# A change to a kernel

A Trainium2 kernel in raw Bass. Each change is traced through the code before it is run; then its result is given, and at the end why.

## The inputs

From the reference program:

~~~python
kernel_name = 'mk_flamingo_gated_d2_seqx_r4_393e32'
~~~

The reference program's inputs, by name, type and shape:

~~~text
x: float32 [2, 512, 256]
ctx_1024: float32 [2, 1024, 256]
mask_BxS2_ff1: float32 [2, 1024]
mask_BxS2_ik0: int32 [2, 1024]
g_xattn: float32 [2]
g_ffn: float32 [2]
L0_xattn_cos: float32 [1024, 32]
L0_xattn_sin: float32 [1024, 32]
L0_xattn_ln_lat_g: float32 [256]
L0_xattn_ln_lat_b: float32 [256]
L0_xattn_ln_ctx_g: float32 [256]
L0_xattn_ln_ctx_b: float32 [256]
L0_xattn_Wq: float32 [256, 1024]
L0_xattn_Wkv: float32 [256, 2048]
L0_xattn_Wo: float32 [1024, 256]
L0_xattn_bo: float32 [256]
L0_ffn_clip_x: float32 [1]
L0_ffn_clip_down: float32 [1]
L0_ffn_w_gate: float32 [704, 256]
L0_ffn_w_up: float32 [704, 256]
L0_ffn_w_down: float32 [256, 704]
L1_xattn_Wq: float32 [256, 256]
L1_xattn_bq: float32 [256]
L1_xattn_Wk: float32 [256, 256]
L1_xattn_bk: float32 [256]
L1_xattn_Wv: float32 [256, 256]
L1_xattn_bv: float32 [256]
L1_xattn_Wo: float32 [256, 256]
L1_xattn_bo: float32 [256]
L1_ffn_kernel: float32 [256, 256]
L1_ffn_bias: float32 [256]
L1_ffn_a: float32 [256, 16]
L1_ffn_b: float32 [16, 256]
~~~

## The kernel

This version passes the check below. Parts that the changes do not touch are left out, as marked.

~~~python
from contextlib import ExitStack
import concourse.bass as bass
from concourse import mybir
F32 = mybir.dt.float32
F32R = mybir.dt.float32r
BF16 = mybir.dt.bfloat16
I32 = mybir.dt.int32
ALU = mybir.AluOpType
ACT = mybir.ActivationFunctionType
AX = mybir.AxisListType
ABSMAX = bass.bass_isa.ReduceOp.absmax
P = 128
D = 256
KC = D // P
NB = 2
S = 512
SK = 1024
QT = S // P
KT = SK // P
NT = NB * QT
CT = NB * KT
TOK = NB * S
CTOK = NB * SK
H0 = 16
DH0 = 64
INNER = H0 * DH0
PAIRS = H0 // 2
# ... lines 28 to 30 left out
FF = 704
FT = -(-FF // P)
# ... lines 33 to 40 left out
def f32(ap):
    return ap.bitcast(F32)
class Steps:
    def __init__(self, engine, semaphore):
        self.engine, self.semaphore, self.count = engine, semaphore, 0
# ... lines 46 to 58 left out
def allocate(nc, ctx, tag):
    def sb(name, shape, dt=F32):
        return ctx.enter_context(nc.sbuf_tensor(f"{tag}_{name}", shape, dt))
    def ps(name, shape, dt=F32):
        return ctx.enter_context(nc.psum_tensor(f"{tag}_{name}", shape, dt))
    def sem(name):
        return ctx.enter_context(nc.semaphore(f"{tag}_{name}"))
# ... lines 66 to 68 left out
        last = steps.step(dve.bn_stats(stats[:, t, :], x[:, t, :]))
    steps.done(last)
    for t in range(tiles):
        last = steps.step(dve.bn_aggr(mv[:, t, :], stats[:, t, :]))
# ... lines 73 to 77 left out
        last = steps.step(dve.tensor_scalar(y[:, t, :], x[:, t, :], mv[:, t, 0:1], rstd[:, t:t + 1],
                                            ALU.subtract, ALU.mult))
    steps.done(last)
def prepare(nc, A, K):
    with ExitStack() as ctx:
        sb, ps, sem = allocate(nc, ctx, "prep")
# ... lines 84 to 89 left out
        w_rows = sb("w_rows", [P, 2, KC, D])
# ... lines 91 to 98 left out
        values = sb("values", [P, 3, S])
# ... lines 100 to 106 left out
        tr = [ps(f"tr{i}", [P, S]) for i in range(4)]
# ... lines 108 to 111 left out
        s_rows = sem("rows")
        s_tr, s_evac, s_split = sem("tr"), sem("evac"), sem("split")
# ... lines 114 to 117 left out
        chunks = ([("cos", h) for h in range(2)] + [("sin", h) for h in range(2)]
                  + [("w", m) for m in range(2)]
                  + [("raw", (k, c)) for k in range(KC) for c in range(CT // 4)]
                  + [("ctx", (k, c)) for k in range(KC) for c in range(CT // 4)]
                  + [("lat", (k, c)) for k in range(KC) for c in range(NT // 4)])
# ... lines 123 to 131 left out
        block = ctx.enter_context(nc.Block())
# ... lines 133 to 157 left out
        def _(act):
# ... lines 159 to 178 left out
            for c, (kind, index) in enumerate(chunks):
# ... lines 180 to 190 left out
                else:
# ... lines 192 to 194 left out
                    act.activation(destination(kind, index)[0], tr[c % 4][:, :], ACT.Identity,
                                   bias=ln_b[:, i, k:k + 1], scale=ln_g[:, i, k:k + 1]).then_inc(s_evac, 1)
# ... lines 197 to 204 left out
        @block.gpsimd
        def _(pool):
            pool.memset(K["ident"][:, :], 0.0).then_inc(s_ident0, 1)
            pool.memset(K["ones"][:, :], 1.0)
            pool.wait_ge(s_ident0, 1)
            pool.affine_select(out=K["ident"][:, :], in_=K["ident"][:, :], compare_op=ALU.not_equal, fill=1.0,
                               base=0, pattern=[[-1, P]], channel_multiplier=1).then_inc(s_ident, 1)
        @block.vector
        def _(dve):
            steps = Steps(dve, s_dve)
            dve.wait_ge(s_load["rot"], 32)
            for q in range(4):
                steps.step(dve.tensor_copy(rot_quad[:, 0, :, q, :], rot_rows[:, 0]))
                last = steps.step(dve.tensor_scalar(rot_quad[:, 1, :, q, :], rot_rows[:, 1],
                                                    1.0 if q % 2 == 0 else -1.0, None, ALU.mult))
            steps.done(last)
            dve.sem_inc(s_rows, 1)
            dve.wait_ge(s_load["ctx"], 32)
            layer_norm_statistics(dve, None, steps, ctx_rows, CT, stats, mv, rstd, s_var, s_std)
            dve.wait_ge(s_std, 1)
            layer_norm_rows(dve, steps, ctx_rows, ctx_norm, CT, mv, rstd)
            dve.sem_inc(s_rows, 1)
            dve.wait_ge(s_load["x"], 32)
            for n, (src, dst) in enumerate(((K["x"], x_norm), (x_norm, x_norm))):
                layer_norm_statistics(dve, None, steps, src, NT, stats, mv, rstd, s_var, s_std)
                dve.wait_ge(s_std, n + 2)
                layer_norm_rows(dve, steps, src, dst, NT, mv, rstd)
            dve.sem_inc(s_rows, 1)
            dve.wait_ge(s_load["mask"], 32)
            steps.step(dve.tensor_scalar(bias[:, :], verse[:, :], 0.0, VERSE_BIAS, ALU.is_gt, ALU.mult))
# ... lines 235 to 238 left out
            dve.tensor_tensor(bias_lo, bias[:, :], f32(bias_hi), ALU.subtract).then_inc(s_bias, 1)
            for c, (kind, index) in enumerate(chunks):
                if kind not in split_kinds:
                    continue
                slot, hi, lo = destination(kind, index)
                dve.wait_ge(s_evac, c + 1)
                steps.link(dve.tensor_copy(hi, slot))
                dve.tensor_tensor(lo, slot, f32(hi), ALU.subtract).then_inc(s_split, 1)
# ... lines 247 to 255 left out
            for j in range(CT // 2):
                dve.wait_ge(s_vmm, j + 1)
                for i in range(2):
                    last = dve.tensor_tensor(K["v1"][:, 2 * j + i, :], tr[2 + j % 2][:, i * D:(i + 1) * D],
# ... lines 260 to 262 left out
        def _(pe):
            pe.wait_ge(s_ident, 1)
            for c, (kind, index) in enumerate(chunks):
# ... lines 266 to 273 left out
                for i in range(4):
                    if kind in ("cos", "sin"):
                        src = rot_quad[:, 0 if kind == "cos" else 1, 4 * index + i].rearrange("p q d -> p (q d)")
                    elif kind == "w":
                        src = w_rows[:, index, i % 2, (i // 2) * P:(i // 2 + 1) * P]
                    else:
                        k, g = index
                        rows = {"raw": ctx_rows, "ctx": ctx_norm, "lat": x_norm}[kind]
                        src = rows[:, 4 * g + i, k * P:(k + 1) * P]
# ... lines 283 to 302 left out
def attend_rotary(nc, A, K):
    with ExitStack() as ctx:
        sb, ps, sem = allocate(nc, ctx, "rot")
        w_rows = sb("w_rows", [P, KC, 3, P])
        w_hi = sb("w_hi", [P, KC, 2, P], F32R)
        w_lo = sb("w_lo", [P, KC, 2, P], F32R)
        w_v = sb("w_v", [P, KC, P])
        keys = [[sb(f"keys{b}{h}", [P, SK], F32R) for h in range(2)] for b in range(2)]
        q_hi = [[sb(f"q_hi{b}{h}", [P, S], F32R) for h in range(2)] for b in range(2)]
        q_lo = [[sb(f"q_lo{b}{h}", [P, S], F32R) for h in range(2)] for b in range(2)]
        values = [sb(f"values{b}", [P, KT, P]) for b in range(2)]
# ... lines 314 to 319 stand in the diff
        k_hi = sb("k_hi", [P, SK], F32R)
        k_lo = sb("k_lo", [P, SK], F32R)
# ... lines 322 to 352 stand in the diff
                cols = bass.ts(pair, P)
# ... lines 354 to 360 stand in the diff
                    for src, dst in ((qs_hi, q_hi), (qs_lo, q_lo)):
# ... lines 362 to 389 stand in the diff
        def _(pe):
# ... lines 391 to 413 stand in the diff
                        at = b * SK + ((chunk - 3) * 4 + t) * P
                        for k in range(KC):
                            mm = pe.matmul(out[:, t * P:(t + 1) * P], K["ctxT"][:, k, at:at + P], w_v[:, k, :],
                                           start=k == 0, stop=k == KC - 1)
                mm.then_inc(s_proj, 1)
            def score(n, b, kt):
                u = KT * n + kt
                pe.wait_ge(s_exp, u + 1)
                for h in range(2):
                    k_tile = keys[b][h][:, kt * P:(kt + 1) * P]
                    out = scores[kt % 2][:, h * S:(h + 1) * S]
                    pe.matmul(out, k_tile, q_hi[b][h][:, :], start=True, stop=False)
                    mm = pe.matmul(out, k_tile, q_lo[b][h][:, :], start=False, stop=True)
# ... lines 427 to 578 stand in the diff
                    u = KT * n + kt
# ... lines 580 to 670 stand in the diff
            for t in range(NT):
                dve.wait_ge(s_mm, t + 1)
                if t >= 2:
                    dve.wait_ge(s_out, t - 1)
                dve.tensor_tensor(part[:, t % 2, :], mm_ps[t % 2][:, :], bo[:, :], ALU.add).then_inc(s_part, 1)
                dve.wait_ge(s_part, t + 1)
                dve.scalar_tensor_tensor(out=K["x"][:, t, :], in0=part[:, t % 2, :], scalar=K["gates"][:, 0:1],
                                         in1=K["x"][:, t, :], op0=ALU.mult, op1=ALU.add).then_inc(s_out, 1)
def feed_quantised(nc, A, K):
    with ExitStack() as ctx:
        sb, ps, sem = allocate(nc, ctx, "ffq")
        w_rows = [sb("gate_rows", [P, FT, D]), sb("up_rows", [P, FT, D]), sb("down_rows", [P, KC, FF])]
# ... lines 683 to 705 left out
        part = sb("part", [P, 2, D])
        tr = [ps(f"tr{i}", [P, 2 * S], BF16) for i in range(2)]
        gu = [[ps(f"gu{i}{j}", [P, S]) for j in range(2)] for i in range(2)]
        mm_ps = [ps(f"mm{i}", [P, D]) for i in range(2)]
        s_w = [sem(f"w{i}") for i in range(3)]
        s_dve, s_var, s_std = sem("dve"), sem("var"), sem("std")
        s_wint, s_xint, s_hint = sem("wint"), sem("xint"), sem("hint")
        s_tr, s_evac, s_diag, s_bcast = sem("tr"), sem("evac"), sem("diag"), sem("bcast")
# ... lines 714 to 716 left out
        s_mm, s_part, s_out, s_zero = sem("mm"), sem("part"), sem("out"), sem("zero")
# ... lines 718 to 721 left out
        chunks = w_chunks + x_chunks
        def rows_of(t):
            return P if t < FT - 1 else FLAST
        block = ctx.enter_context(nc.Block())
        @block.sync
        def _(sp):
            for i, w in enumerate((A["w_gate"], A["w_up"])):
                sp.dma_start(w_rows[i][:, 0:FT - 1, :], w[0:(FT - 1) * P, :].rearrange("(t p) d -> p t d", p=P)) \
                    .then_inc(s_w[i], 16)
                sp.dma_start(w_rows[i][0:FLAST, FT - 1, :], w[(FT - 1) * P:FF, :]).then_inc(s_w[i], 16)
            sp.dma_start(w_rows[2][:, :, :], A["w_down"].rearrange("(o p) i -> p o i", p=P)).then_inc(s_w[2], 16)
        @block.gpsimd
        def _(pool):
            for i, part in enumerate((w_rows[0][FLAST:P, FT - 1, :], w_rows[1][FLAST:P, FT - 1, :],
                                      hidden[FLAST:P, FT - 1, :], h_max[:, :, :], w_int[2][:, :, FF:FT * P])):
                pool.memset(part, 0.0).then_inc(s_zero, 1)
                pool.wait_ge(s_zero, i + 1)
            for n, dst in enumerate((XMAX, HMAX)):
                pool.wait_ge(s_amax, n + 1)
                pool.partition_all_reduce(small[:, dst:dst + 1], small[:, 8 + n:9 + n], P, ABSMAX).then_inc(s_all, 1)
# ... lines 742 to 778 left out
            steps.link(dve.tensor_copy(ident_bf[:, :], K["ident"][:, :]))
# ... lines 780 to 795 left out
                dve.tensor_scalar(diag[:, o, :], K["ident"][:, :], w_scale[:, 2, o:o + 1], None, ALU.mult) \
# ... lines 797 to 904 left out
        sb, ps, sem = allocate(nc, ctx, "q2")
        x_norm = sb("x_norm", [P, NT, D])
        x_t = sb("x_t", [P, KC, TOK])
        w_rows = sb("w_rows", [P, KC, D])
# ... lines 909 to 916 left out
        tr = [ps(f"tr{i}", [P, S]) for i in range(4)]
        mm_ps = [ps(f"mm{i}", [P, S]) for i in range(2)]
        s_w, s_dve, s_var, s_std, s_rows = sem("w"), sem("dve"), sem("var"), sem("std"), sem("rows")
        s_tr, s_evac, s_mm, s_q, s_split, s_out = sem("tr"), sem("evac"), sem("mm"), sem("q"), sem("split"), sem("out")
        chunks = [("w", 0)] + [("x", (k, b)) for b in range(NB) for k in range(KC)]
        block = ctx.enter_context(nc.Block())
        @block.sync
        def _(sp):
            sp.dma_start(w_rows[:, :, :], A["wq1"].rearrange("(o p) i -> p o i", p=P)).then_inc(s_w, 16)
            sp.dma_start(bq[:, :], A["bq1"].rearrange("(k p) -> p k", p=P), allow_slow_non_contiguous=True).then_inc(s_w, 16)
            for j in range(KC * NB):
                b, o = j // KC, j % KC
                sp.wait_ge(s_split, j + 1)
                for part, dram in ((q_hi, K["queries_hi"]), (q_lo, K["queries_lo"])):
                    sp.dma_start(dram[o * P:(o + 1) * P, b * S:(b + 1) * S], f32(part[:, j, :])).then_inc(s_out, 16)
            sp.wait_ge(s_out, 32 * KC * NB)
# ... lines 933 to 959 left out
        def _(act):
            act.wait_ge(s_var, 1)
            act.activation(rstd[:, :], rstd[:, :], ACT.Sqrt).then_inc(s_std, 1)
            for c, (kind, index) in enumerate(chunks):
                act.wait_ge(s_tr, c + 1)
                if kind == "w":
                    dst = w_t[:, :, :].rearrange("p k o -> p (k o)")
                else:
                    k, b = index
                    dst = x_t[:, k, b * S:(b + 1) * S]
                act.activation(dst, tr[c % 4][:, :], ACT.Copy).then_inc(s_evac, 1)
# ... lines 971 to 988 left out
def attend_masked(nc, A, K):
    SMALL = 96
    HALVES = 2 * QT * 4
    AHEAD = 4
    with ExitStack() as ctx:
        sb, ps, sem = allocate(nc, ctx, "msk")
        keys = [sb(f"keys{b}", [P, 4, SK], F32R) for b in range(2)]
        queries = [sb(f"queries{b}", [P, 4, S], F32R) for b in range(2)]
        max_queries = [sb(f"max_queries{b}", [SMALL, 4, S], F32R) for b in range(2)]
        values = [sb(f"values{b}", [P, KT, 4, 2, DH1]) for b in range(2)]
        probs = [sb(f"probs{i}", [P, 2 * S]) for i in range(4)]
# ... lines 1000 to 1003 left out
        out_t = sb("out_t", [P, S])
        rden = sb("rden", [P, QT, 4])
        scores = [ps(f"scores{i}", [P, 2 * S]) for i in range(2)]
        half_ps = [ps(f"half{i}", [P, S]) for i in range(2)]
        acc = ps("acc", [P, S])
        aux = ps("aux", [P, S])
# ... lines 1010 to 1014 left out
            sem("half"), sem("red"), sem("max"), sem("neg_hi"), sem("neg"), sem("turn_max"), sem("neg_t"),
            sem("negdma"))
        s_scores, s_exp, s_av, s_values = sem("scores"), sem("exp"), sem("av"), sem("values")
        s_out_t, s_turned, s_rden, s_norm = sem("out_t"), sem("turned"), sem("rden"), sem("norm")
        parts = (("keys_hi", "queries_hi"), ("keys_hi", "queries_lo"), ("keys_lo", "queries_hi"),
                 ("keys_lo", "queries_lo"))
        block = ctx.enter_context(nc.Block())
# ... lines 1022 to 1087 left out
            def attend(n, b, kt):
                pe.wait_ge(s_exp, 16 * n + 2 * kt + 2 + 2)
                for h in range(4):
                    mm = pe.matmul(acc[32 * h:32 * h + 32, :],
                                   values[b][:, kt, h, :, :].rearrange("p a d -> p (a d)"),
                                   probs[(2 * kt + h // 2) % 4][:, (h % 2) * S:(h % 2 + 1) * S],
                                   start=kt == 0, stop=kt == KT - 1)
                mm.then_inc(s_av, 1)
# ... lines 1096 to 1182 left out
            def section(quad, b, more):
                n = 2 * quad + b
                if more:
                    stage_values(quad + b, 1 - b, 8 * n + 2)
# ... lines 1187 to 1211 left out
            def normalise(n, quad, b):
                dve.wait_ge(s_turned, n + 2)
                dve.wait_ge(s_norm, n + 1)
                turned = aux[:, :].rearrange("p (t h c) -> p t h c", t=QT, h=4)
                dve.reciprocal(rden[:, :, :], turned[:, :, :, DH1]).then_inc(s_rden, 1)
                dve.wait_ge(s_rden, n + 1)
                for qt in range(QT):
                    last = dve.tensor_tensor(
                        K["attn_rows"][:, b * QT + qt, :].rearrange("p (g h d) -> p g h d", h=4, d=DH1)[:, quad],
                        turned[:, qt, :, 0:DH1], rden[:, qt, :].unsqueeze(2).to_broadcast([P, 4, DH1]), ALU.mult)
                last.then_inc(s_norm, 1)
            def section(quad, b, more):
                n = 2 * quad + b
                if more:
                    for j in range(HALVES):
                        reduce_half(n + 1, j)
                    negate_max(n + 1)
                normalise(n, quad, b)
            each_section(dve, section)
def finish(nc, A, K):
    with ExitStack() as ctx:
        sb, ps, sem = allocate(nc, ctx, "fin")
        w_rows = sb("w_rows", [P, KC, D])
        w_t = sb("w_t", [P, KC, D])
        rows_t = sb("rows_t", [P, KC, TOK])
        bo = sb("bo", [P, D])
# ... lines 1238 to 1242 left out
        part = sb("part", [P, 2, D])
# ... lines 1244 to 1250 left out
        tr = [ps(f"tr{i}", [P, S]) for i in range(4)]
        mm_ps = [ps(f"mm{i}", [P, D]) for i in range(2)]
        low = [ps(f"low{i}", [RANK, S]) for i in range(2)]
        s_w, s_kern, s_load, s_dve, s_var, s_std, s_rows = (
            sem("w"), sem("kern"), sem("load"), sem("dve"), sem("var"), sem("std"), sem("rows"))
        s_tr, s_evac, s_mm, s_part, s_out = sem("tr"), sem("evac"), sem("mm"), sem("part"), sem("out")
        s_low, s_low_t, s_amax, s_all, s_wint, s_store = (
            sem("low"), sem("low_t"), sem("amax"), sem("all"), sem("wint"), sem("store"))
        chunks = [("w", (0, 0))] + [("attn", (k, b)) for b in range(NB) for k in range(KC)] \
            + [("x", (k, b)) for b in range(NB) for k in range(KC)]
        block = ctx.enter_context(nc.Block())
        @block.sync
        def _(sp):
            sp.dma_start(w_rows[:, :, :], A["wo1"].rearrange("(o p) i -> p o i", p=P)).then_inc(s_w, 16)
            sp.dma_start(kern[:, :, :], A["kern"].rearrange("(k p) n -> p k n", p=P)).then_inc(s_kern, 16)
            sp.dma_start(bo[:, :], A["bo1"].partition_broadcast(P)).then_inc(s_load, 16)
            sp.dma_start(ff_bias[:, :], A["ff_bias"].partition_broadcast(P)).then_inc(s_load, 16)
            sp.dma_start(lora_a[:, :, :], A["lora_a"].rearrange("(k p) n -> p k n", p=P)).then_inc(s_load, 16)
            sp.dma_start(lora_b[:, :], A["lora_b"]).then_inc(s_load, 16)
            for t in range(NT):
                sp.wait_ge(s_out, NT + t + 1)
                sp.dma_start(A["out"][t // QT, (t % QT) * P:(t % QT + 1) * P, :], y[:, t, :]).then_inc(s_store, 16)
            sp.wait_ge(s_store, 16 * NT)
        @block.gpsimd
        def _(pool):
            pool.wait_ge(s_amax, 1)
            pool.partition_all_reduce(small[:, 1:2], small[:, 0:1], P, ABSMAX).then_inc(s_all, 1)
        @block.tensor
        def _(pe):
            def turn(c):
                kind, (k, b) = chunks[c]
                if c >= 4:
                    pe.wait_ge(s_evac, c - 3)
                for i in range(4):
                    if kind == "w":
                        src = w_rows[:, i % 2, (i // 2) * P:(i // 2 + 1) * P]
                    else:
                        src = (K["attn_rows"] if kind == "attn" else x_norm)[:, b * QT + i, k * P:(k + 1) * P]
                    mm = pe.transpose(tr[c % 4][:, i * P:(i + 1) * P], src, K["ident"][:, :])
                mm.then_inc(s_tr, 1)
# ... lines 1291 to 1321 left out
        def _(act):
            def evacuate(c):
                kind, (k, b) = chunks[c]
                act.wait_ge(s_tr, c + 1)
                if kind == "w":
                    dst = w_t[:, :, :].rearrange("p k o -> p (k o)")
                else:
                    dst = (rows_t if kind == "attn" else x_t)[:, k, b * S:(b + 1) * S]
# ... lines 1330 to 1340 left out
        def _(dve):
# ... lines 1342 to 1352 left out
            dve.sem_inc(s_wint, 1)
            dve.wait_ge(s_load, 64)
            def residual(t, bias, gate, dst):
                j = t if gate == 1 else NT + t
                dve.wait_ge(s_mm, j + 1)
                if j >= 2:
                    dve.wait_ge(s_out, j - 1)
                dve.tensor_tensor(part[:, t % 2, :], mm_ps[t % 2][:, :], bias[:, :], ALU.add).then_inc(s_part, 1)
                dve.wait_ge(s_part, j + 1)
                dve.scalar_tensor_tensor(out=dst[:, t, :], in0=part[:, t % 2, :], scalar=K["gates"][:, gate:gate + 1],
                                         in1=K["x"][:, t, :], op0=ALU.mult, op1=ALU.add).then_inc(s_out, 1)
            for t in range(NT):
                residual(t, bo, 1, K["x"])
            dve.wait_ge(s_out, NT)
# ... lines 1367 to 1369 left out
            dve.sem_inc(s_rows, 1)
            for t in range(NT):
                residual(t, ff_bias, 3, y)
def gated_cross_attention(nc, A):
    with ExitStack() as ctx:
        K = {}
        for name, shape, dt in (("x", [P, NT, D], F32), ("gates", [P, 4], F32), ("clips", [P, 2], F32),
# ... lines 1377 to 1383 stand in the diff
                                    ("latT_hi", [P, KC, TOK], F32R), ("latT_lo", [P, KC, TOK], F32R),
                                    ("cosT", [P, SK], F32), ("sinT", [P, SK], F32)):
                K[name] = first.enter_context(nc.sbuf_tensor(f"first_{name}", shape, dt))
            prepare(nc, A, K)
# ... lines 1388 to 1391 left out
        with nc.sbuf_tensor("kept_attn_rows", [P, NT, D], F32) as attn_rows:
# ... lines 1393 to 1419 left out
~~~

## The check

Each version is built for the chip and then run in the instruction-level simulator with its race detector on. The run must end, and the outputs must be finite and agree with the reference within bounds. A version can fail by a data race, a semaphore race, a deadlock, NaN or inf, wrong values, a read of memory that it has not written, or a refusal by the build. The simulator fills memory that was never written with NaN and refuses most reads of bytes that still belong to an earlier tile.

## Change 1, to the kernel above

~~~diff
--- before.py
+++ after.py
@@ -314,6 +314,7 @@
         probs = [sb(f"probs{i}", [P, 2 * S]) for i in range(4)]
         sum_first = sb("sum_first", [P, 2 * S])
         sum_last = sb("sum_last", [P, 2 * S])
+        swapped = sb("swapped", [P, 2, S])
         rot_a = sb("rot_a", [P, S])
         rot_b = sb("rot_b", [P, S])
         rot_k = sb("rot_k", [P, 2, S])
@@ -322,31 +323,36 @@
         qs_hi = sb("qs_hi", [P, S], F32R)
         qs_lo = sb("qs_lo", [P, S], F32R)
         out_t = sb("out_t", [P, S])
-        rden = sb("rden", [P, QT * 2])
-        out_rows = [sb(f"out_rows{b}", [P, QT, P]) for b in range(2)]
+        rden = sb("rden", [P, S])
+        out_n = [sb(f"out_n{b}", [P, S]) for b in range(2)]
         scores = [ps(f"scores{i}", [P, 2 * S]) for i in range(2)]
         proj = [ps(f"proj{i}", [P, S]) for i in range(2)]
         acc = ps("acc", [P, S])
-        aux = ps("aux", [P, S])
-        s_w, s_wsplit = sem("w"), sem("wsplit")
+        den = ps("den", [P, S])
+        s_w, s_wsplit_hi, s_wsplit = sem("w"), sem("wsplit_hi"), sem("wsplit")
         s_proj = sem("proj")
-        s_qhi, s_rotk, s_khi = sem("qhi"), sem("rotk"), sem("khi")
-        s_proj_dve, s_proj_act = sem("proj_dve"), sem("proj_act")
-        s_rot = sem("rot")
-        s_qs, s_ks = sem("qs"), sem("ks")
-        s_qdma, s_kdma = sem("qdma"), sem("kdma")
+        s_swap, s_turn_a, s_turn, s_rotk, s_khi = sem("swap"), sem("turn_a"), sem("turn"), sem("rotk"), sem("khi")
+        s_qhi, s_qs, s_ks = sem("qhi"), sem("qs"), sem("ks")
+        s_values = sem("values")
+        s_qdma, s_kdma = sem("qdma"), [sem(f"kdma{c}") for c in range(2)]
         s_scores, s_exp, s_clip = sem("scores"), sem("exp"), sem("clip")
         s_sum_first, s_sum_last, s_av = sem("sum_first"), sem("sum_last"), sem("av")
-        s_out_t, s_den, s_rden, s_turned, s_norm = sem("out_t"), sem("den"), sem("rden"), sem("turned"), sem("norm")
+        s_out_t, s_den, s_rden, s_norm = sem("out_t"), sem("den"), sem("rden"), sem("norm")
         s_store = [sem(f"store{b}") for b in range(NB)]
-        s_wsplit_hi = sem("wsplit_hi")
+        SUMS = 5
         block = ctx.enter_context(nc.Block())
         def each_section(engine, section):
-            with engine.Fori(0, PAIRS - 1) as pair:
+            for b in range(NB):
+                section(0, b, True)
+            with engine.Fori(1, PAIRS - 1) as pair:
                 for b in range(NB):
                     section(pair, b, True)
             for b in range(NB):
                 section(PAIRS - 1, b, b == 0)
+        def is_first(pair, b):
+            return isinstance(pair, int) and pair == 0 and b == 0
+        def is_last_pair(pair):
+            return isinstance(pair, int) and pair == PAIRS - 1
         @block.sync
         def _(sp):
             def load_weights(pair):
@@ -354,7 +360,7 @@
                 for m, w in enumerate((A["wq"], A["wkv"][:, 0:INNER], A["wkv"][:, INNER:2 * INNER])):
                     sp.dma_start(w_rows[:, :, m, :], w.rearrange("(k p) n -> p k n", p=P)[:, :, cols]) \
                         .then_inc(s_w, 16)
-            def spread(n, parity):
+            def spread_queries(n, parity):
                 sp.wait_ge(s_qs, n + 1)
                 for h in range(2):
                     rows = slice(h * DH0, (h + 1) * DH0)
@@ -362,28 +368,38 @@
                         for half in range(2):
                             sp.dma_start(f32(dst[parity][h][half * DH0:(half + 1) * DH0, :]), f32(src[rows, :])) \
                                 .then_inc(s_qdma, 16)
-                sp.wait_ge(s_ks, 2 * n + 2)
+            def spread_keys(n, parity, c):
+                pos = slice(c * S, (c + 1) * S)
+                sp.wait_ge(s_ks, 2 * n + c + 1)
                 for h in range(2):
                     rows = slice(h * DH0, (h + 1) * DH0)
                     for half, src in enumerate((k_hi, k_lo)):
-                        sp.dma_start(f32(keys[parity][h][half * DH0:(half + 1) * DH0, :]), f32(src[rows, :])) \
-                            .then_inc(s_kdma, 16)
+                        sp.dma_start(f32(keys[parity][h][half * DH0:(half + 1) * DH0, pos]), f32(src[rows, pos])) \
+                            .then_inc(s_kdma[c], 16)
+            def store_output(n, pair, b):
+                sp.wait_ge(s_norm, n + 1)
+                sp.dma_start(K["attended_t"][bass.ts(pair, P), b * S:(b + 1) * S], out_n[b][:, :]) \
+                    .then_inc(s_store[b], 16)
             for b in range(NB):
                 sp.sem_inc(s_store[b], 16)
             load_weights(0)
-            spread(0, 0)
+            spread_queries(0, 0)
+            for c in range(2):
+                spread_keys(0, 0, c)
             def section(pair, b, more):
                 n = 2 * pair + b
-                if more and b == 0:
+                if b == 0 and not is_last_pair(pair):
                     sp.wait_ge(s_wsplit, pair + 1)
-                    if not isinstance(pair, int):
-                        load_weights(pair + 1)
+                    load_weights(pair + 1)
                 if more:
-                    spread(n + 1, 1 - b)
-                sp.wait_ge(s_norm, n + 2)
-                sp.dma_start(K["attended"].rearrange("(t p) c -> p t c", p=P)[:, b * QT:(b + 1) * QT, bass.ts(pair, P)],
-                             out_rows[b][:, :, :]).then_inc(s_store[b], 16)
+                    spread_queries(n + 1, 1 - b)
+                if not is_first(pair, b):
+                    store_output(n - 1, pair - 1 + b, 1 - b)
+                if more:
+                    for c in range(2):
+                        spread_keys(n + 1, 1 - b, c)
             each_section(sp, section)
+            store_output(2 * PAIRS - 1, PAIRS - 1, 1)
             for b in range(NB):
                 sp.wait_ge(s_store[b], 16 * PAIRS + 16)
         @block.tensor
@@ -391,23 +407,17 @@
             def project(n, b, chunk):
                 out = proj[(b + chunk) % 2]
                 if chunk < 2:
-                    pe.wait_ge(s_proj_act, 2 * n + 1 + chunk)
+                    pe.wait_ge(s_values, 2 * n + 1 + chunk)
                 elif chunk == 2:
                     pe.wait_ge(s_qs, n + 1)
                 else:
-                    pe.wait_ge(s_proj_dve, 2 * n + chunk - 2)
-                if chunk == 0:
-                    passes = [(w, x, k) for w, x in ((w_hi, K["latT_hi"]), (w_hi, K["latT_lo"]), (w_lo, K["latT_hi"]))
-                              for k in range(KC)]
+                    pe.wait_ge(s_turn_a, 2 * n + chunk - 2)
+                if chunk < 3:
+                    at = b * S if chunk == 0 else b * SK + (chunk - 1) * S
+                    x_hi, x_lo = (K["latT_hi"], K["latT_lo"]) if chunk == 0 else (K["ctxT_hi"], K["ctxT_lo"])
+                    passes = [(w, x, k) for w, x in ((w_hi, x_hi), (w_hi, x_lo), (w_lo, x_hi)) for k in range(KC)]
                     for i, (w, x, k) in enumerate(passes):
-                        mm = pe.matmul(out[:, :], w[:, k, 0, :], x[:, k, b * S:(b + 1) * S],
-                                       start=i == 0, stop=i == len(passes) - 1)
-                elif chunk < 3:
-                    at = b * SK + (chunk - 1) * S
-                    passes = [(w, x, k) for w, x in ((w_hi, K["ctxT_hi"]), (w_hi, K["ctxT_lo"]), (w_lo, K["ctxT_hi"]))
-                              for k in range(KC)]
-                    for i, (w, x, k) in enumerate(passes):
-                        mm = pe.matmul(out[:, :], w[:, k, 1, :], x[:, k, at:at + S],
+                        mm = pe.matmul(out[:, :], w[:, k, min(chunk, 1), :], x[:, k, at:at + S],
                                        start=i == 0, stop=i == len(passes) - 1)
                 else:
                     for t in range(4):
@@ -427,152 +437,168 @@
                 mm.then_inc(s_scores, 1)
             def attend(n, b, kt):
                 pe.wait_ge(s_clip, KT * n + kt + 1)
+                if kt == 0:
+                    pe.wait_ge(s_values, 2 * n + 4)
+                    pe.wait_ge(s_out_t, n + 1)
                 for h in range(2):
                     rows = slice(h * DH0, (h + 1) * DH0)
                     mm = pe.matmul(acc[rows, :], values[b][:, kt, rows], probs[kt % 4][:, h * S:(h + 1) * S],
                                    start=kt == 0, stop=kt == KT - 1)
                 mm.then_inc(s_av, 1)
-            pe.sem_inc(s_turned, 1)
+            def denominators(n):
+                pe.wait_ge(s_norm, n + 1)
+                for i, part in enumerate((sum_first, sum_last)):
+                    pe.wait_ge((s_sum_first, s_sum_last)[i], (SUMS * (n + 2), n + 2)[i])
+                    for h in range(2):
+                        mm = pe.matmul(den[h * DH0:(h + 1) * DH0, :], K["ones"][:, 0:DH0], part[:, h * S:(h + 1) * S],
+                                       start=i == 0, stop=i == 1)
+                mm.then_inc(s_den, 1)
             pe.sem_inc(s_den, 1)
             pe.wait_ge(s_wsplit, 1)
             for chunk in range(5):
                 project(0, 0, chunk)
             def section(pair, b, more):
                 n = 2 * pair + b
-                at_step = {0: (0,), 1: (1,), 3: (2,), 4: (3,)}
                 pe.wait_ge(s_qdma, 16 * 8 * (n + 1))
-                pe.wait_ge(s_kdma, 16 * 4 * (n + 1))
-                pe.wait_ge(s_proj_act, 2 * n + 4)
-                pe.wait_ge(s_out_t, n + 1)
                 for kt in range(KT):
+                    if kt % 4 == 0:
+                        pe.wait_ge(s_kdma[kt // 4], 16 * 4 * (n + 1))
                     score(n, b, kt)
-                    if more:
-                        if kt == 0 and b == 1:
+                    if more and 2 <= kt < 7:
+                        if kt == 2 and b == 1:
                             pe.wait_ge(s_wsplit, pair + 2)
-                        for chunk in at_step.get(kt, ()):
-                            project(n + 1, 1 - b, chunk)
+                        project(n + 1, 1 - b, kt - 2)
                     if kt >= 2:
                         attend(n, b, kt - 2)
-                attend(n, b, KT - 2)
-                attend(n, b, KT - 1)
-                if more:
-                    project(n + 1, 1 - b, 4)
-                pe.wait_ge(s_sum_first, 3 * n + 3)
-                pe.wait_ge(s_sum_last, 3 * n + 6)
-                pe.wait_ge(s_norm, n + 1)
-                for qt in range(QT):
-                    for h in range(2):
-                        at = h * S + qt * P
-                        for i, part in enumerate((sum_first, sum_last)):
-                            mm = pe.matmul(aux[:, qt * 2 + h:qt * 2 + h + 1], part[:, at:at + P], K["ones"][:, 0:1],
-                                           start=i == 0, stop=i == 1)
-                mm.then_inc(s_den, 1)
-                pe.wait_ge(s_rden, n + 1)
-                pe.wait_ge(s_out_t, n + 2)
-                for qt in range(QT):
-                    mm = pe.transpose(aux[:, qt * P:(qt + 1) * P], out_t[:, qt * P:(qt + 1) * P], K["ident"][:, :])
-                mm.then_inc(s_turned, 1)
+                    elif not is_first(pair, b):
+                        attend(n - 1, 1 - b, KT - 2 + kt)
+                        if kt == 1:
+                            denominators(n - 1)
             each_section(pe, section)
+            for kt in (KT - 2, KT - 1):
+                attend(2 * PAIRS - 1, 1, kt)
+            denominators(2 * PAIRS - 1)
         @block.scalar
         def _(act):
             act.sem_inc(s_exp, 2)
-            act.sem_inc(s_proj_act, 2)
+            act.sem_inc(s_values, 2)
             act.sem_inc(s_out_t, 1)
             def queries_hi(n, b, first=False):
                 act.wait_ge(s_proj, 5 * n + 1)
                 if not first:
                     act.wait_ge(s_qdma, 16 * 8 * n)
                 act.activation(qs_hi[:, :], proj[b][:, :], ACT.Copy).then_inc(s_qhi, 1)
+            def swap_keys(n, b, c, first=False):
+                act.wait_ge(s_proj, 5 * n + 2 + c)
+                if not first:
+                    act.wait_ge(s_turn, 2 * n + c - 1)
+                for q in range(4):
+                    src, dst = slice(32 * (q ^ 1), 32 * (q ^ 1) + 32), slice(32 * q, 32 * q + 32)
+                    last = act.activation(swapped[dst, c, :], proj[(b + 1 + c) % 2][src, :], ACT.Copy)
+                last.then_inc(s_swap, 1)
             def values_out(n, b, c):
                 act.wait_ge(s_proj, 5 * n + 4 + c)
                 act.activation(values[b][:, 4 * c:4 * c + 4, :].rearrange("p t d -> p (t d)"),
-                               proj[(b + 3 + c) % 2][:, :], ACT.Copy).then_inc(s_proj_act, 1)
+                               proj[(b + 3 + c) % 2][:, :], ACT.Copy).then_inc(s_values, 1)
+            def output_out(n):
+                act.wait_ge(s_av, KT * n + KT + 4)
+                act.wait_ge(s_norm, n + 1)
+                act.activation(out_t[:, :], acc[:, :], ACT.Copy).then_inc(s_out_t, 1)
             queries_hi(0, 0, first=True)
-            values_out(0, 0, 0)
-            values_out(0, 0, 1)
+            for c in range(2):
+                swap_keys(0, 0, c, first=True)
+            for c in range(2):
+                values_out(0, 0, c)
             def section(pair, b, more):
                 n = 2 * pair + b
                 for kt in range(KT):
                     u = KT * n + kt
                     act.wait_ge(s_scores, u + 1)
                     act.wait_ge(s_av, u + 1)
-                    if kt >= 4:
-                        act.wait_ge(s_sum_first, 3 * n + (1, 1, 2, 3)[kt - 4])
+                    if kt in (2, 3):
+                        act.wait_ge(s_sum_last, n + 1)
                     else:
-                        act.wait_ge(s_sum_last, 3 * n + (1, 1, 2, 3)[kt])
+                        act.wait_ge(s_sum_first, SUMS * n + {0: 4, 1: 5, 4: 6, 5: 6, 6: 7, 7: 8}[kt])
                     act.activation(probs[kt % 4][:, :], scores[kt % 2][:, :], ACT.Exp, scale=DH0 ** -0.5) \
                         .then_inc(s_exp, 1)
-                    if more and kt == 0:
-                        queries_hi(n + 1, 1 - b)
-                    if more and kt == 5:
-                        values_out(n + 1, 1 - b, 0)
-                act.wait_ge(s_av, KT * n + KT + 4)
-                act.wait_ge(s_turned, n + 1)
-                act.activation(out_t[:, :], acc[:, :], ACT.Copy).then_inc(s_out_t, 1)
-                if more:
-                    values_out(n + 1, 1 - b, 1)
+                    if kt == 1 and not is_first(pair, b):
+                        output_out(n - 1)
+                    if more:
+                        if kt == 2:
+                            queries_hi(n + 1, 1 - b)
+                        elif kt in (3, 4):
+                            swap_keys(n + 1, 1 - b, kt - 3)
+                        elif kt in (5, 6):
+                            values_out(n + 1, 1 - b, kt - 5)
             each_section(act, section)
+            output_out(2 * PAIRS - 1)
         @block.gpsimd
         def _(pool):
             pool.sem_inc(s_av, 4)
+            pool.sem_inc(s_sum_first, SUMS)
             def section(pair, b, more):
                 n = 2 * pair + b
-                for kt in range(1, 4):
+                for kt in range(1, SUMS + 1):
                     pool.wait_ge(s_clip, KT * n + kt + 1)
                     if kt == 1:
                         pool.wait_ge(s_den, n + 1)
                         pool.tensor_tensor(sum_first[:, :], probs[0][:, :], probs[1][:, :], ALU.add) \
                             .then_inc(s_sum_first, 1)
                     else:
-                        pool.wait_ge(s_sum_first, 3 * n + kt - 1)
-                        pool.tensor_tensor(sum_first[:, :], sum_first[:, :], probs[kt][:, :], ALU.add) \
+                        pool.wait_ge(s_sum_first, SUMS * (n + 1) + kt - 1)
+                        pool.tensor_tensor(sum_first[:, :], sum_first[:, :], probs[kt % 4][:, :], ALU.add) \
                             .then_inc(s_sum_first, 1)
             each_section(pool, section)
         @block.vector
         def _(dve):
-            dve.sem_inc(s_sum_last, 3)
+            dve.sem_inc(s_sum_last, 1)
             dve.sem_inc(s_norm, 1)
-            def split_weights(pair):
-                dve.wait_ge(s_w, 48 * (pair + 1))
-                dve.tensor_copy(w_v[:, :, :], w_rows[:, :, 2, :])
-                dve.tensor_copy(w_hi[:, :, :, :], w_rows[:, :, 0:2, :]).then_inc(s_wsplit_hi, 1)
-                dve.wait_ge(s_wsplit_hi, pair + 1)
-                dve.tensor_tensor(w_lo[:, :, :, :], w_rows[:, :, 0:2, :], f32(w_hi[:, :, :, :]), ALU.subtract) \
-                    .then_inc(s_wsplit, 1)
+            def split_weights(pair, step):
+                if step == 0:
+                    dve.wait_ge(s_w, 48 * (pair + 1))
+                    dve.tensor_copy(w_v[:, :, :], w_rows[:, :, 2, :])
+                    dve.tensor_copy(w_hi[:, :, :, :], w_rows[:, :, 0:2, :]).then_inc(s_wsplit_hi, 1)
+                else:
+                    dve.wait_ge(s_wsplit_hi, pair + 1)
+                    dve.tensor_tensor(w_lo[:, :, :, :], w_rows[:, :, 0:2, :], f32(w_hi[:, :, :, :]), ALU.subtract) \
+                        .then_inc(s_wsplit, 1)
             def queries_lo(n, b):
                 dve.wait_ge(s_qhi, n + 1)
                 dve.tensor_tensor(qs_lo[:, :], proj[b][:, :], f32(qs_hi[:, :]), ALU.subtract).then_inc(s_qs, 1)
-            def turn_keys(n, b, c, part, first=False):
+            def turn_keys(n, b, c, first=False):
                 pos = slice(c * S, (c + 1) * S)
-                chunk = proj[(b + 1 + c) % 2]
-                if part == 0:
-                    dve.wait_ge(s_proj, 5 * n + 2 + c)
-                    if not first or c > 0:
-                        dve.wait_ge(s_rotk, 2 * n + c)
-                    if not first:
-                        dve.wait_ge(s_ks, 2 * n + c - 1)
-                    dve.tensor_tensor(rot_a[:, :], chunk[:, :], K["cosT"][:, pos], ALU.mult)
-                for q in (0, 1) if part == 0 else (2, 3):
-                    src, dst = slice(32 * (q ^ 1), 32 * (q ^ 1) + 32), slice(32 * q, 32 * q + 32)
-                    last = dve.tensor_tensor(rot_b[dst, :], chunk[src, :], K["sinT"][src, pos], ALU.mult)
-                if part == 1:
-                    last.then_inc(s_proj_dve, 1)
-                    dve.wait_ge(s_proj_dve, 2 * n + c + 1)
-                    dve.tensor_tensor(rot_k[:, c, :], rot_a[:, :], rot_b[:, :], ALU.add).then_inc(s_rotk, 1)
-            def split_keys(n, c, first=False):
-                pos = slice(c * S, (c + 1) * S)
+                dve.wait_ge(s_swap, 2 * n + c + 1)
+                if not first or c > 0:
+                    dve.wait_ge(s_rotk, 2 * n + c)
+                dve.tensor_tensor(rot_a[:, :], proj[(b + 1 + c) % 2][:, :], K["cosT"][:, pos], ALU.mult) \
+                    .then_inc(s_turn_a, 1)
+                dve.tensor_tensor(rot_b[:, :], swapped[:, c, :], K["sinT"][:, pos], ALU.mult).then_inc(s_turn, 1)
+                dve.wait_ge(s_turn, 2 * n + c + 1)
+                if not first:
+                    dve.wait_ge(s_ks, 2 * n + c - 1)
+                dve.tensor_tensor(rot_k[:, c, :], rot_a[:, :], rot_b[:, :], ALU.add).then_inc(s_rotk, 1)
                 dve.wait_ge(s_rotk, 2 * n + c + 1)
-                if c == 0 and not first:
-                    dve.wait_ge(s_kdma, 16 * 4 * n)
+                if not first:
+                    dve.wait_ge(s_kdma[c], 16 * 4 * n)
                 dve.tensor_copy(k_hi[:, pos], rot_k[:, c, :]).then_inc(s_khi, 1)
                 dve.wait_ge(s_khi, 2 * n + c + 1)
                 dve.tensor_tensor(k_lo[:, pos], rot_k[:, c, :], f32(k_hi[:, pos]), ALU.subtract).then_inc(s_ks, 1)
-            split_weights(0)
+            def invert(n, part):
+                dve.wait_ge(s_den, n + 2)
+                half = slice(part * S // 2, (part + 1) * S // 2)
+                if part == 0:
+                    dve.wait_ge(s_norm, n + 1)
+                dve.reciprocal(rden[:, half], den[:, half]).then_inc(s_rden, 1)
+            def normalise(n, pair, b):
+                dve.wait_ge(s_out_t, n + 2)
+                dve.wait_ge(s_rden, 2 * n + 2)
+                dve.wait_ge(s_store[b], 16 * pair + 16)
+                dve.tensor_tensor(out_n[b][:, :], out_t[:, :], rden[:, :], ALU.mult).then_inc(s_norm, 1)
+            for step in range(2):
+                split_weights(0, step)
             queries_lo(0, 0)
             for c in range(2):
-                turn_keys(0, 0, c, 0, first=True)
-                turn_keys(0, 0, c, 1, first=True)
-                split_keys(0, c, first=True)
+                turn_keys(0, 0, c, first=True)
             def section(pair, b, more):
                 n = 2 * pair + b
                 for kt in range(KT):
@@ -580,91 +606,56 @@
                     slot = probs[kt % 4]
                     dve.wait_ge(s_exp, u + 3)
                     dve.tensor_scalar(slot[:, :], slot[:, :], EXP_HI, EXP_LO, ALU.min, ALU.max).then_inc(s_clip, 1)
-                    if kt >= 5:
-                        dve.wait_ge(s_clip, u + 1)
-                        if kt == 5:
-                            dve.wait_ge(s_den, n + 1)
-                            dve.tensor_tensor(sum_last[:, :], probs[0][:, :], probs[1][:, :], ALU.add) \
-                                .then_inc(s_sum_last, 1)
-                        else:
-                            dve.wait_ge(s_sum_last, 3 * n + kt - 6 + 4)
-                            dve.tensor_tensor(sum_last[:, :], sum_last[:, :], slot[:, :], ALU.add) \
-                                .then_inc(s_sum_last, 1)
-                    if more:
-                        if kt == 1:
-                            queries_lo(n + 1, 1 - b)
-                        if kt in (2, 4):
-                            if kt == 4:
-                                split_keys(n + 1, 0)
-                            turn_keys(n + 1, 1 - b, kt // 2 - 1, 0)
-                        if kt in (3, 5):
-                            turn_keys(n + 1, 1 - b, kt // 2 - 1, 1)
-                        if kt == 6:
-                            split_keys(n + 1, 1)
-                dve.wait_ge(s_den, n + 2)
-                dve.wait_ge(s_norm, n + 1)
-                dve.reciprocal(rden[:, :], aux[:, 0:2 * QT]).then_inc(s_rden, 1)
-                dve.wait_ge(s_rden, n + 1)
-                dve.wait_ge(s_turned, n + 2)
-                dve.wait_ge(s_store[b], 16 * pair + 16)
-                dve.tensor_tensor(out_rows[b][:, :, :].rearrange("p t (h d) -> p (t h) d", h=2),
-                                  aux[:, :].rearrange("p (t h d) -> p (t h) d", t=QT, h=2),
-                                  rden[:, :].unsqueeze(2).to_broadcast([P, 2 * QT, DH0]), ALU.mult) \
-                    .then_inc(s_norm, 1)
-                if more and b == 0 and not isinstance(pair, int):
-                    dve.wait_ge(s_proj, 5 * n + 10)
-                    split_weights(pair + 1)
+                    if kt < 2 and b == 1 and more:
+                        if kt == 0:
+                            dve.wait_ge(s_proj, 5 * n + 5)
+                        split_weights(pair + 1, kt)
+                    if kt in (2, 3) and not is_first(pair, b):
+                        invert(n - 1, kt - 2)
+                    if kt == 2 and more:
+                        queries_lo(n + 1, 1 - b)
+                    if kt == 3 and not is_first(pair, b):
+                        normalise(n - 1, pair - 1 + b, 1 - b)
+                    if kt in (4, 5) and more:
+                        turn_keys(n + 1, 1 - b, kt - 4)
+                dve.wait_ge(s_clip, KT * n + KT)
+                dve.wait_ge(s_den, n + 1)
+                dve.tensor_tensor(sum_last[:, :], probs[2][:, :], probs[3][:, :], ALU.add).then_inc(s_sum_last, 1)
             each_section(dve, section)
+            n = 2 * PAIRS - 1
+            for part in range(2):
+                invert(n, part)
+            normalise(n, PAIRS - 1, 1)
 def project_first(nc, A, K):
     with ExitStack() as ctx:
         sb, ps, sem = allocate(nc, ctx, "wo0")
-        rows = sb("rows", [P, NT, INNER])
         rows_t = sb("rows_t", [P, INNER // P, TOK])
         w = sb("w", [P, INNER // P, D])
         bo = sb("bo", [P, D])
         part = sb("part", [P, 2, D])
-        tr = [ps(f"tr{i}", [P, S]) for i in range(4)]
         mm_ps = [ps(f"mm{i}", [P, D]) for i in range(2)]
-        s_w, s_bo, s_rows = sem("w"), sem("bo"), [sem(f"rows{t}") for t in range(NT)]
-        s_tr, s_evac, s_mm, s_part, s_out = sem("tr"), sem("evac"), sem("mm"), sem("part"), sem("out")
-        chunks = [(b, i) for b in range(NB) for i in range(INNER // P)]
+        s_w, s_bo, s_rows = sem("w"), sem("bo"), [sem(f"rows{i}") for i in range(4)]
+        s_mm, s_part, s_out = sem("mm"), sem("part"), sem("out")
         block = ctx.enter_context(nc.Block())
         @block.sync
         def _(sp):
-            for t in range(NT):
-                sp.dma_start(rows[:, t, :], K["attended"][t * P:(t + 1) * P, :]).then_inc(s_rows[t], 16)
             sp.dma_start(w[:, :, :], A["wo"].rearrange("(i p) n -> p i n", p=P)).then_inc(s_w, 16)
+            for i in range(4):
+                at = slice(i * TOK // 4, (i + 1) * TOK // 4)
+                sp.dma_start(rows_t[:, :, at], K["attended_t"].rearrange("(i p) t -> p i t", p=P)[:, :, at]) \
+                    .then_inc(s_rows[i], 16)
             sp.dma_start(bo[:, :], A["bo"].partition_broadcast(P)).then_inc(s_bo, 16)
         @block.tensor
         def _(pe):
-            def turn(c):
-                b, i = chunks[c]
-                if c >= 4:
-                    pe.wait_ge(s_evac, c - 3)
-                for t in range(QT):
-                    if i == 0:
-                        pe.wait_ge(s_rows[b * QT + t], 16)
-                    mm = pe.transpose(tr[c % 4][:, t * P:(t + 1) * P], rows[:, b * QT + t, i * P:(i + 1) * P],
-                                      K["ident"][:, :])
-                mm.then_inc(s_tr, 1)
-            def product(t):
-                pe.wait_ge(s_evac, INNER // P * (t // QT + 1))
+            pe.wait_ge(s_w, 16)
+            for t in range(NT):
+                pe.wait_ge(s_rows[t // 2], 16)
                 if t >= 2:
                     pe.wait_ge(s_part, t - 1)
                 for i in range(INNER // P):
                     mm = pe.matmul(mm_ps[t % 2][:, :], rows_t[:, i, t * P:(t + 1) * P], w[:, i, :],
                                    start=i == 0, stop=i == INNER // P - 1)
                 mm.then_inc(s_mm, 1)
-            for c in range(len(chunks)):
-                turn(c)
-            pe.wait_ge(s_w, 16)
-            for t in range(NT):
-                product(t)
-        @block.scalar
-        def _(act):
-            for c, (b, i) in enumerate(chunks):
-                act.wait_ge(s_tr, c + 1)
-                act.activation(rows_t[:, i, b * S:(b + 1) * S], tr[c % 4][:, :], ACT.Copy).then_inc(s_evac, 1)
         @block.vector
         def _(dve):
             dve.wait_ge(s_bo, 16)
@@ -1377,7 +1368,7 @@
                                 ("ident", [P, P], F32), ("ones", [P, P], F32), ("v1", [P, CT, D], F32)):
             K[name] = ctx.enter_context(nc.sbuf_tensor(f"kept_{name}", shape, dt))
         for name, shape in (("keys_hi", [D, CTOK]), ("keys_lo", [D, CTOK]), ("queries_hi", [D, TOK]),
-                            ("queries_lo", [D, TOK]), ("attended", [TOK, INNER]), ("key_bias", [NB, 2, 4, SK])):
+                            ("queries_lo", [D, TOK]), ("attended_t", [INNER, TOK]), ("key_bias", [NB, 2, 4, SK])):
             K[name] = nc.dram_tensor(f"scratch_{name}", shape, F32, kind="Internal").ap()
         with ExitStack() as first:
             for name, shape, dt in (("ctxT", [P, KC, CTOK], F32), ("ctxT_hi", [P, KC, CTOK], F32R), ("ctxT_lo", [P, KC, CTOK], F32R),
~~~

### Trace

1. The hunks in order.
 - Allocations: adds `swapped` [P,2,S]; `rden` grows to [P,S]; `out_rows` becomes `out_n`; bank `aux` becomes `den`; `s_kdma` splits in two; `s_swap`, `s_turn_a`, `s_turn`, `s_values` are new; `each_section` peels pair 0.
 - Sync: `spread` splits into queries and keys; `store_output` writes `attended_t` one section late.
 - Tensor: `project` waits on `s_values` and `s_turn_a`; `denominators` fills `den`; the last two `attend` calls move into the next section.
 - Scalar: adds `swap_keys` and `output_out`; new waits on sums.
 - Gpsimd: five adds per section instead of three. Vector: one `sum_last` add, a new `turn_keys`, `invert`, `normalise`.
 - `project_first`: loads `rows_t` directly, with no transposes. Scratch: `attended` becomes `attended_t`.

2. PSUM space and legality. `scores` takes 2 x 2 banks, `proj` 2, `acc` 1, `den` 1: 8 banks. Each `den` product is 64 x 512 fp32, one bank, on quadrants 0-1 for h=0 and 2-3 for h=1. By the Trainium skill's PSUM page `start` clears bits only on the quadrants written, so the two open groups do not disturb each other. SBUF grows by about 6 KiB per partition (4096 for `swapped`, 2016 for `rden`).

3. Is a `proj` bank overwritten too early? `project(n,b,chunk)` uses `proj[(b+chunk)%2]`. For n=1, b=1: chunk 0 takes proj[1] and waits `s_values` 3, that is 2 initial plus `values_out(0,0,0)`, which read proj[(0+3)%2]=proj[1]. Chunk 1 waits 4 and takes proj[0], read by `values_out(0,0,1)`. Chunk 2 waits `s_qs` 2, after `queries_lo(1)`. Chunks 3 and 4 wait `s_turn_a` 3 and 4; each of those reads follows `dve.wait_ge(s_swap, 2 * n + c + 1)`, so the scalar read is over as well. No bank is reused early.

4. Are the four `probs` slots freed? Initial `s_sum_first` is 5, and section n brings it to 5n+10. Exp kt=4 (slot 0) waits 5n+6, the add of kt 0 and 1. kt=6 waits 5n+7, kt=7 waits 5n+8. For the next section kt=0 waits 5(n+1)+4=5n+9, the add that read kt 4; kt=1 waits 5n+10. kt 2 and 3 wait `s_sum_last` n+1, which section n-1's closing add of slots 2 and 3 supplies. PE readers: `s_av` u+1 with 4 initial means attend u-4 is done. The counts agree.

5. `sum_first` is rewritten only after `s_den` n+1, reached by 1 initial plus `denominators(0..n-1)`. `sum_last` has the same wait before its add. `denominators(n)` waits 5(n+2) and n+2, both reached after section n. These match.

6. Can a cycle form? In section n+1 PE issues score 0, attend(n,6), score 1, attend(n,7), `denominators(n)`. Exp kt=2 needs `s_sum_last` n+2, produced at the end of vector section n, which needs `s_den` n+1 from PE kt=1 of section n. `output_out(n)` needs all eight attends, issued by PE kt=1, and attend(n+1,0) after it needs `s_out_t` n+2. Exp kt=2 needs attend(n,6), already issued. No ring closes on itself.

7. Key spreading. `s_kdma[c]` gets 4 x 16 per section; PE waits 64(n+1) at kt 0 and 4. Could the next section's increments satisfy it early? The next `k_hi` write waits `dve.wait_ge(s_kdma[c], 16 * 4 * n)`, and the next DMAs wait the `s_ks` that follows, so only one section's batch is in flight per semaphore. `swapped[:, c]` is rewritten after `s_turn` 2n+c-1, the previous section's product. Closed by those waits.

8. Weights. `split_weights(pair+1, 0)` at b=1, kt=0 follows `s_proj` 5n+5, the last projection of section n; PE at kt=2 waits `s_wsplit` pair+2. The reload of `w_rows` waits for the previous `s_wsplit`.

9. When is `out_n` ready? `dve.sem_inc(s_norm, 1)` sets 1, and each `normalise(n, ...)` ends in `.then_inc(s_norm, 1)`, so after `normalise(0)` the value is 2, after `normalise(n)` n+2. The users that need the previous section, `denominators(n)`, `invert(n, 0)` and `output_out(n)`, wait n+1, which fits. `store_output(n, ...)` needs `normalise(n)` itself, yet has `sp.wait_ge(s_norm, n + 1)`; the removed line was `sp.wait_ge(s_norm, n + 2)`. Does something else order the read?

10. Run section 1 on sync. `spread_queries(2, 0)` waits `s_qs` 3, given by `queries_lo(2, 0)` in vector section 1 at kt=2. Then `store_output(0, 0, 0)` waits `s_norm` 1, met since the start, and the DMA reads `out_n[0]`. `normalise(0, 0, 0)` is placed at kt=3 of vector section 1, behind the clip of kt=3 and `invert(0, 1)`, so it follows the `s_qs` increment. Its guard `dve.wait_ge(s_store[b], 16 * pair + 16)` asks 16, which the initial `sp.sem_inc(s_store[b], 16)` gives. So neither the write waits for the read nor the read for the write.

11. A middle trip, n=5: `store_output(4, 2, 0)` waits `s_norm` 5, reached by `normalise(3)`; `normalise(4)` gives 6. Its `s_store[0]` wait is 48: 16 initial plus the stores of sections 0 and 2. Again unordered. The last, `store_output(15, 7, 1)`, waits 16 while `normalise(15)` gives 17. Every store is one short.

12. Rotation sign. `prepare` makes the sine rows positive for even q, negative for odd. The old line multiplied `chunk[src, :]` by `sinT[src, pos]`; now `swapped[dst]` holds that source row but is multiplied by `sinT` at the destination rows. For q=0 the old term was -x1 sin, the new one is +x1 sin. `prepare` has no hunk, so the keys turn the opposite way while queries stay unrotated: finite wrong values, provided nothing stops the run earlier.

13. `project_first`: quarters of 256 tokens, `s_rows[t // 2]` covers tiles 2i and 2i+1; sync waits both `s_store` totals, 144, before the block ends. Layout [INNER, TOK] agrees with the `out_n` rows. This holds.

14. Ranking. The store of `out_n` and the `normalise` write are unordered in every section, beginning in section 1, well before any output comparison. The same early DMA may also pick up bytes not yet written, but the missing order is the direct fault. The sine sign would come second. The forecast is a data race on `out_n[0]`.

Verdict before the run: it fails with a data race (chance of passing: 2 in 100).

### Result

The version failed with a data race.

~~~text
RaceCondition: Single-core race (core 0)
READ(rot_out_n0) without proper synchronization with prior op WRITE(rot_out_n0) which is DVE instruction #216, but this READ is only synchronized with DVE instructions through #213. The current op is SDMA packets on HWDGE queue of SP (qSPDynamicHW) engines 0,1,2,3,4,5,6,7,8,9,10,11,12,13,14,15 (#76 on engine 0).
Prior Instruction I-2367 : DVE TensorTensor wait:S[rot_store0]>=16 out=[dt.float32@rot_out_n0_set:[[512, 128], [1, 512]]] in=[dt.float32@rot_out_t_set:[[512, 128], [1, 512]], dt.float32@rot_rden_set:[[512, 128], [1, 512]]] op=AluOpType.mult  update:S[rot_norm]++1
Current Instruction I-756 :  SP DMACopy wait:S[rot_norm]>=1 out=[dt.float32@scratch_attended_t_set:[[1024, 128], [1, 512]]] in=[dt.float32@rot_out_n0_set:[[512, 128], [1, 512]]] queue=qSPDynamicHW mode=Copy oob_is_err=True cce_op=AluOpType.bypass single_packet=False ant_dge_precooked=True  update:S[rot_store0]+=16
~~~

## Trying a fix

Steps 9 and 10 found it: the `SP DMACopy` waiting `S[rot_norm]>=1` is `store_output(0, 0, 0)`, and DVE #216 is the unawaited `normalise` write of `rot_out_n0`. The wait must count n+2. Step 12's reversed sine sign is mended too, by subtracting `rot_b`.

~~~diff
--- before.py
+++ after.py
@@ -378,5 +378,5 @@
                             .then_inc(s_kdma[c], 16)
             def store_output(n, pair, b):
-                sp.wait_ge(s_norm, n + 1)
+                sp.wait_ge(s_norm, n + 2)
                 sp.dma_start(K["attended_t"][bass.ts(pair, P), b * S:(b + 1) * S], out_n[b][:, :]) \
                     .then_inc(s_store[b], 16)
@@ -577,5 +577,5 @@
                 if not first:
                     dve.wait_ge(s_ks, 2 * n + c - 1)
-                dve.tensor_tensor(rot_k[:, c, :], rot_a[:, :], rot_b[:, :], ALU.add).then_inc(s_rotk, 1)
+                dve.tensor_tensor(rot_k[:, c, :], rot_a[:, :], rot_b[:, :], ALU.subtract).then_inc(s_rotk, 1)
                 dve.wait_ge(s_rotk, 2 * n + c + 1)
                 if not first:
~~~

Count n+2 is reached by `normalise(n)`, in vector section n+1 at kt=3. That call needs only earlier stores, so no cycle forms, and the next key spread needs only later vector work. Subtracting gives -x1 sin for q=0 and +x0 sin for q=1, the old terms, with no count or space changed. The remaining risk is a further fault in the many new waits that the first race hid; the recounted ones agree, so a pass is likely. Chance of passing: 88 in 100.

The patched version passed the check.

The pass confirms that both edits together satisfy the check, in the simulator and not on a chip. The wait cures the race: each store now follows its own `normalise`, and stays one section late, so nothing of the change is given up. The subtraction restores the old rotation terms by recount, but no run tested it alone. Reversing the signs of the sine rows in `prepare` would be another place, if no left-out line reads `sinT`.

## Why change 1 failed

A DMA that reads what a compute engine other than its issuer wrote needs a wait, direct or through other waits, on a count that cannot be reached before this write is done. The rule rests on the Trainium skill's architecture page, by which engines run in parallel and synchronize only through semaphores. Before the change, the removed wait for n + 2 in the sync engine's `section` supplied this order. A chip would be harmed: the DMA can send stale or unwritten bytes to `attended_t`.

The trace in hindsight. The forecast of a data race on `out_n[0]` was right. Steps 9 and 10 decided it, and they hold: the count of `s_norm` and the placing of the store ahead of `normalise(0, 0, 0)`. Step 12's second fault, the sine sign, could not show in the failing run, which stopped before any output was compared; the patched version mends it by subtracting `rot_b`. That the sign alone would fail the check is not run. The pass also shows that the remaining waits, counted in steps 3 to 8, raise no complaint in the simulator.

To carry over. When a store is moved a section later and its wait is rewritten with a new index, recount the semaphore from its initial increment and check that the awaited value cannot be reached before its own producer has finished.
